# Decoder layer with quantised attention projections and four-bit feed-forward weights

A Trainium2 kernel in raw Bass, and a series of changes to it. Each change is traced through the code, then its result is given.

`make_plan` builds one list of steps, and SP, TensorE, ScalarE, Pool and the Vector engine each walk that list and issue their own parts of it. Semaphores order the engines: `abank_full` and `abank_done` pass `act_bank` between TensorE and ScalarE, `bank_full` and `bank_free` pass the two `dve_bank` tensors, and `pair_full` and `pair_free` pass the halves of `st_bank`. During the 32 attention slots and after them, gather units expand four-bit weights into `w_gu` and `w_down`: TensorE broadcasts zero points and scales from `s_rows` and adds the values to the zero points, ScalarE copies the centred values out (the centring, below), and the Vector engine multiplies. Memory is reused, so `ctx_raw`, the raw context that the `ctx_op` steps quantise, lies in `w_gu[:, 0, 0:3, :]`, where gate weights are written later.

## The inputs

The reference program's inputs, by name, type and shape:

~~~text
x: float32 [2, 256, 512]
ctx_4096: float32 [2, 512, 512]
L0_attn_ln_w: float32 [512]
L0_attn_ln_b: float32 [512]
L0_attn_Wq: float32 [512, 512]
L0_attn_Wk: float32 [128, 512]
L0_attn_Wv: float32 [128, 512]
L0_attn_Wo: float32 [512, 512]
L0_xattn_x1_scale: float32 [1]
L0_xattn_x1_zp: float32 [1]
L0_xattn_x2_scale: float32 [1]
L0_xattn_x2_zp: float32 [1]
L0_ffn_gate_qweight: int32 [64, 1376]
L0_ffn_gate_scales: float32 [4, 1376]
L0_ffn_gate_qzeros: int32 [4, 172]
L0_ffn_gate_g_idx: int32 [512]
L0_ffn_up_qweight: int32 [64, 1376]
L0_ffn_up_scales: float32 [4, 1376]
L0_ffn_up_qzeros: int32 [4, 172]
L0_ffn_up_g_idx: int32 [512]
L0_ffn_down_qweight: int32 [172, 512]
L0_ffn_down_scales: float32 [10, 512]
L0_ffn_down_qzeros: int32 [10, 64]
L0_ffn_down_g_idx: int32 [1376]
~~~

## The kernel

This version passes the check below. Parts that the changes do not touch are left out, as marked.

~~~python
from contextlib import ExitStack
import concourse.bass as bass
from concourse import mybir
F32, BF16, FP16, I32 = mybir.dt.float32, mybir.dt.bfloat16, mybir.dt.float16, mybir.dt.int32
ALU, ACT, AX = mybir.AluOpType, mybir.ActivationFunctionType, mybir.AxisListType
P = 128
B, S, D = 2, 256, 512
TILES = B * S // P
TPB = S // P
DC = D // P
HEADS, KV, DH = 32, 8, 16
REP = HEADS // KV
QKC = (HEADS + KV) * DH // P
WQ, WK, WV = 0, HEADS * DH, (HEADS + KV) * DH
WALL = (HEADS + 2 * KV) * DH
SET = 8
SETS = HEADS // SET
PAIRS = SET // 2
KROWS = 4 * DH + 2
INTER = 1376
FC = -(-INTER // P)
GU, GD = D // P, INTER // P
MAGIC = 12582912.0
QB = 127.0
LN_EPS = 1e-5
ACT_MIN = 1e-5
PIECES = [(0, 512), (512, 512), (1024, INTER - 1024)]
def fwidth(j):
    return min(P, INTER - j * P)
def down_rows(j):
    if j < 8:
        return j, 8
    if j < 10:
        return 1024 + (j - 8), 2
    return 1280, 1
def gather_units():
    return [("gu", (m, c, p)) for p in range(len(PIECES)) for m in (1, 0) for c in range(DC)] + \
           [("down", j) for j in range(FC)]
def post_steps(b):
    return [(k, b) for k in ("attn_max", "attn_round", "attn_T", "attn_proj", "attn_ln", "ln_T", "ctx_mm", "ctx_ln", "x2_T")]
LEAD = 6
SLOTS = B * SETS * PAIRS
DOWN_EARLY = 5
DOWN_CUTS = [(0, 4), (4, 8), (8, FC)]
def spread(steps, first, last):
    return [(first + n * (last - first) // len(steps), step) for n, step in enumerate(steps)]
def W(n):
    return [("warm", n)] if n else []
def make_plan():
    plan = [("const", 0), ("wsum", 0), ("ln1", 0), ("xqT", 0), ("xqT", 1), ("wscale", 0), ("ln1", 1), ("xqT", 2), ("xqT", 3),
            ("weights", 0), ("rowscale", 0), ("rowscale", 1), ("indices", 0)]
    ctx = [("ctx_op", (b, part, k)) for b in range(B) for part in range(2) for k in range(4)]
    for b in range(B):
        for c in (QKC - 1, *range(QKC - 1)):
            plan += [("qk", (b, c))]
            if (b, c) != (0, QKC - 1):
                plan += ctx[:1]
                ctx = ctx[1:]
    plan += [("qk_end", 0)]
    plan += [("v", t) for t in range(TILES)] + [("split", 0), ("ints", 0)]
    maxima = [("max", (s, q, pair)) for s in range(B * SETS) for q in range(TPB) for pair in range(PAIRS)]
    def max_steps(first, last):
        out = []
        for kind, (s, q, pair) in maxima[first:last]:
            out.append((kind, (s, q, pair)))
            if pair == PAIRS - 1:
                out.append(("max_end", (s, q)))
                if q == TPB - 1:
                    out.append(("maxT", s))
        return out
    extra = {z: [] for z in range(SLOTS + 1)}
    gather = gather_units()
    gu, down = gather[:6 * 4], gather[6 * 4:]
    half = SLOTS // B
    for z, step in spread(gu, 0, half) + spread(post_steps(0), half + 2, half + 9) + spread(down[:DOWN_EARLY], half, SLOTS):
        extra[z].append(step)
    ffn = [("ffn", (0, j)) for j in range(FC)]
    for z, step in spread(ffn[:6], half + 10, SLOTS):
        extra[z].append(step)
    ffn = ffn[6:]
    down = down[DOWN_EARLY:]
    lead = max_steps(0, 2 * LEAD)
    plan += lead[:3] + [("onehots", 0)] + lead[3:6] + [("split_end", 0)] + lead[6:9] + ctx[:1] + lead[9:12] + ctx[1:2] + lead[12:] + ctx[2:3]
    ctx = ctx[3:]
    for z in range(SLOTS):
        ms = max_steps(2 * (z + LEAD), 2 * (z + LEAD) + 2)
        plan += ms[:1] + [("st", (z // 2, z % 2))] + ms[1:]
        e = list(extra[z])
        plan += e[:1]
        if z % 2 == 0 and z >= 2:
            plan += [("pv", z // 2 - 1)]
        if z % PAIRS == 1 and z > PAIRS:
            plan += [("norm", z // PAIRS - 1)]
        plan += e[1:]
        if z < 2:
            plan += ctx[:2]
            ctx = ctx[2:]
        if z in (8, 9):
            plan += [("ctx_sum", z - 8)]
    plan += [("pv", SLOTS // 2 - 1), ("norm", B * SETS - 1)]
    post = post_steps(1)
    fill = ffn + down[:2] + [("down_mm", (0, 0, c)) for c in range(2)] + down[2:4] + [("down_mm", (0, 0, 2)), ("down_out", (0, 0))] + \
        [("down_mm", (0, 1, c)) for c in range(3)] + [("down_out", (0, 1))]
    fill = ffn[:] + [down[0], down[1], down[2], down[3], down[4], down[5]]
    for u in range(TPB):
        fill += [("down_mm", (0, u, c)) for c in range(3)] + [("down_out", (0, u))]
    for n, step in enumerate(post):
        k0, k1 = n * len(fill) // len(post), (n + 1) * len(fill) // len(post)
        plan += [step] + fill[k0:k1]
    plan += [("ffn", (1, j)) for j in range(FC)]
    for u in range(TPB):
        plan += [("down_mm", (1, u, c)) for c in range(3)]
    plan += [("down_out", (1, u)) for u in range(TPB)]
    return plan
def decoder_layer(nc, x, ctx, wT, woT, ln_w, ln_b, qscal, gidx, sc_all, zq_all, qg, qu, qd, cst, shifts, out):
    plan = make_plan()
    with ExitStack() as stack:
        def sb(name, shape, dt):
            return stack.enter_context(nc.sbuf_tensor(name, shape, dt))
        def sem(name):
            return stack.enter_context(nc.semaphore(name))
        state = sb("state", [P, TILES, D], F32)
        gb = sb("gb", [P, 2, D], F32)
        attn = gb
        tmp = sb("tmp", [P, TPB, 2, D], F32)
        region_a = sb("region_a", [P, FC * 2 * S], F32)
# ... lines 127 to 151 left out
        ctx_raw = w_gu[:, 0, 0:3, :].rearrange("p c n -> p (c n)")[:, 0:B * DC * D].rearrange(
            "p (b c n) -> p b c n", b=B, c=DC)
        qk_halves = w_up_flat[:, 0:(QKC + 1) * 2 * S // 2].bitcast(FP16).rearrange(
            "p (c a t) -> p c a t", a=2, c=QKC + 1)
        packed = [w_gu[:, m, DC - 1, :].bitcast(I32) for m in range(2)]
        packed_down = sb("packed_down", [P, 3, D], I32)
# ... lines 158 to 164 left out
        onehot = sb("onehot", [P, 19, P], BF16)
        ident = sb("ident", [P, P], F32)
        ident16 = sb("ident16", [P, P], BF16)
        identh = sb("identh", [P, P], FP16)
        ones = sb("ones", [P, P], F32)
        ones16 = sb("ones16", [P, P], BF16)
        rowcode = sb("rowcode", [P, 3, P], F32)
        gix = sb("gix", [P, 19], I32)
        gixf = sb("gixf", [P, 3, 19], F32)
        shift = sb("shift", [P, 3], I32)
        maxT = sb("maxT", [2 * SET, 2, S], FP16)
        small = sb("small", [P, 64], F32)
        stats = sb("stats", [P, TPB, 8], F32)
        mv = sb("mv", [P, TPB, 4], F32)
        rstd = sb("rstd", [P, TPB], F32)
        amax = sb("amax", [P, TPB, 4], F32)
        row_s = sb("row_s", [P, TILES, 4], F32)
        mrow = sb("mrow", [P, TPB, 2, SET], F32)
        mhalf = sb("mhalf", [P, TPB, 2, SET], FP16)
        recip = sb("recip", [P, 2, 2, PAIRS], F32)
        scal = sb("scal", [P, 4], F32)
        gate_act = trig
        diag = probs_flat[:, 0:TILES * P].rearrange("p (u t) -> p u t", u=TILES)
        w_abs = probs_flat[:, DC * D:2 * DC * D].rearrange("p (c n) -> p c n", c=DC)
        def tmp16(u):
            return tmp[:, u, 0, 0:D // 2].bitcast(BF16)
        magic = small[:, 0:1]
        half_neg = small[:, 1:2]
        top, mid = small[:, 2:3], small[:, 3:4]
        inv_n = small[:, 4:8]
        wsum = small[:, 8:12]
        wmean = small[:, 12:16]
        wscale = small[:, 16:20]
        k_fold = small[:, 20:21]
        inv_s = small[:, 24:26]
        off1, off2, ss = small[:, 26:27], small[:, 27:28], small[:, 28:29]
        ss_off1, ss_off2, ss_off12 = small[:, 29:30], small[:, 30:31], small[:, 31:32]
        r_term = small[:, 32:36]
        st_bank = stack.enter_context(nc.psum_tensor("st_bank", [P, 4, 512], F32))
        dve_bank = [stack.enter_context(nc.psum_tensor(f"dve_bank{i}", [P, 512], F32)) for i in range(2)]
        pv_bank = stack.enter_context(nc.psum_tensor("pv_bank", [P, 512], F32))
        act_bank = stack.enter_context(nc.psum_tensor("act_bank", [P, 512], F32))
# ... lines 207 to 240 left out
        scratch = nc.dram_tensor("qk_scratch", [B, QKC + 1, P, 2, S], FP16, kind="Internal").ap()
# ... lines 242 to 248 left out
        def wait_taken(eng, item):
            eng.wait_ge(pair_free[item % 2], item // 2 + 1)
        def wait_exp(eng, n, part):
            wait_taken(eng, st_items["st", (n, part)])
        block = stack.enter_context(nc.Block())
        taken = {}
# ... lines 255 to 260 left out
        def unit_size(unit):
            kind, i = unit
            return (P, PIECES[i[2]][1]) if kind == "gu" else (fwidth(i), D)
        class Ring:
            def __init__(self, slots):
                self.n, self.slots = 0, slots
            def fill(self, eng, free):
                if self.n >= self.slots:
                    eng.wait_ge(free, self.n - self.slots + 1)
                self.n += 1
                return (self.n - 1) % self.slots
            def take(self, eng, full):
                self.n += 1
                eng.wait_ge(full, self.n)
                return (self.n - 1) % self.slots
        class Pairs:
            def __init__(self):
                self.n = 0
            def fill(self, pe):
                if self.n >= 2:
                    pe.wait_ge(pair_free[self.n % 2], self.n // 2)
                self.n += 1
                return (self.n - 1) % 2
            def take(self, eng=None):
                self.n += 1
                if eng is not None:
                    eng.wait_ge(pair_full, self.n)
                return (self.n - 1) % 2
        @block.sync
        def _(sp):
            xt = x.rearrange("b (u p) d -> p (b u) d", p=P)
            sp.dma_start(state[:, 0:TPB, :], xt[:, 0:TPB, :]).then_inc(in_x[0], 16)
            sp.dma_start(gb[:, 0, :], ln_w.partition_broadcast(P)).then_inc(in_gb, 16)
            sp.dma_start(gb[:, 1, :], ln_b.partition_broadcast(P)).then_inc(in_gb, 16)
            sp.dma_start(ident[:, :], cst[:, 0:P]).then_inc(in_cst, 16)
            sp.dma_start(w_raw, wT).then_inc(in_w, 16)
            sp.dma_start(state[:, TPB:, :], xt[:, TPB:, :]).then_inc(in_x[1], 16)
            sp.dma_start(wo_raw, woT).then_inc(in_wo, 16)
            sp.dma_start(trig[:, :, :], cst[:, P:P + 2 * S]).then_inc(in_trig, 16)
            sp.dma_start(scal[:, :], qscal).then_inc(in_s, 16)
            sp.dma_start(shift[:, :], shifts).then_inc(in_s, 16)
            sp.dma_start(gix[:, :], gidx).then_inc(in_s, 16)
            sp.dma_start(zq[96:P, :], zq_all).then_inc(in_sc, 16)
            sp.dma_start(rowcode[:, :, :], cst[:, P + 2 * S:4 * P + 2 * S]).then_inc(in_s, 16)
            halves = 0
            for kind, i in plan:
                if kind == "qk":
                    b, c = i
                    halves += 1
                    sp.wait_ge(halves_ready, halves)
                    n = 2 if c == QKC - 1 else 1
                    sp.dma_start(scratch[b, c:c + n].rearrange("c p a t -> p c (a t)"),
                                 qk_halves[:, c:c + n, :, :].rearrange("p c a t -> p c (a t)")).then_inc(scratch_ready, 16)
                    if halves % QKC == 0:
                        sp.wait_ge(scratch_ready, 16 * halves)
                        for r, a, kc in ((0, 0, QKC - 1), (1, 0, QKC), (2, 1, QKC), (3, 1, QKC - 1)):
                            dst = qk_stack[DH * r:DH * (r + 1), b, :, :]
                            src = scratch[b, :, :, a, :].rearrange("c (j d) t -> d (c j) t", d=DH)
                            sp.dma_start(dst[:, 0:HEADS, :], src[:, 0:HEADS, :]).then_inc(stack_ready[b], 16)
                            sp.dma_start(dst[:, HEADS:, :], src[:, kc * KV:(kc + 1) * KV, :]).then_inc(stack_ready[b], 16)
                if kind == "weights":
                    for b in range(B):
                        sp.dma_start(ctx_raw[:, b, :, :], ctx[:, b, :, :]).then_inc(in_ctx[b], 16)
                if kind == "rowscale" and i == B - 1:
                    sp.wait_ge(w_ready, 2)
                    sp.dma_start(s_f32[0:96, :], sc_all).then_inc(in_sc, 16)
                    sp.dma_start(packed[0], qg).then_inc(in_q, 16)
                    sp.dma_start(packed[1], qu).then_inc(in_q, 16)
                    sp.dma_start(packed_down[:, :, :], qd).then_inc(in_qd, 16)
                if kind == "maxT":
                    s = i
                    sp.wait_ge(abank_done, taken["maxT", s, s])
                    b, h0 = s // SETS, SET * (s % SETS)
                    for a in range(2):
                        sp.dma_start(qk_stack[4 * DH + a:4 * DH + a + 1, b, h0:h0 + SET, :],
                                     maxT[SET * a:SET * (a + 1), s % 2, :]).then_inc(m_stacked[s % 2], 16)
                if kind == "down_out":
                    b, u = i
                    t = TPB * b + u
                    sp.wait_ge(out_ready, t + 1)
                    sp.dma_start(out.rearrange("b (u p) d -> p (b u) d", p=P)[:, t, :],
                                 state[:, t, :]).then_inc(stored, 16)
            sp.wait_ge(stored, 16 * TILES)
        @block.tensor
        def _(pe):
            ring, aring, pairs = Ring(2), Ring(1), Pairs()
            rows = [0]
            def transpose_rows(k):
                rows[0] += 1
                pe.wait_ge(rowq_ready, rows[0])
                aring.fill(pe, abank_done)
                dst = act_bank[:, 0:D // 2].bitcast(BF16)
                src = tmp16(k)
                for c in range(DC):
                    last = pe.transpose(dst[:, c * P:(c + 1) * P], src[:, c * P:(c + 1) * P], ident16[:, :])
                last.then_inc(abank_full, 1)
            for kind, i in plan:
                if kind == "warm":
                    pe.wait_ge(abank_done, aring.n)
                    for _ in range(i):
                        pe.matmul(act_bank[:, 0:P], ones16[:, :], ones16[:, :], start=True, stop=True)
                if kind == "wscale":
                    pe.wait_ge(wsum_ready, 4)
                    k = ring.fill(pe, bank_free)
                    pe.matmul(dve_bank[k][:, 0:4], ones[:, :], wsum, start=True, stop=True).then_inc(bank_full, 1)
                if kind == "xqT":
                    if i == 0:
                        pe.wait_ge(const_ready, 1)
                    transpose_rows(i % TPB)
                if kind == "rowscale":
                    b = i
                    pe.wait_ge(diag_ready, b + 1)
                    k = ring.fill(pe, bank_free)
                    for u in range(TPB):
                        last = pe.matmul(dve_bank[k][:, u * P:(u + 1) * P], ones[:, :], diag[:, TPB * b + u, :], start=True, stop=True)
                    last.then_inc(bank_full, 1)
                if kind == "qk":
                    b, c = i
                    pe.wait_ge(w_ready, 1)
                    pe.wait_ge(abank_done, taken["xqT", TPB * b + TPB - 1, TPB * b + TPB - 1])
                    k = ring.fill(pe, bank_free)
                    for a, w in enumerate((w_q, w_swap)):
# ... lines 383 to 392 left out
                if kind == "ctx_sum":
                    pe.wait_ge(ctx_ready, 2 * (i + 1))
                    k = ring.fill(pe, bank_free)
                    for kc in range(DC):
# ... lines 397 to 408 left out
                if kind == "max":
# ... lines 410 to 414 left out
                    for e in range(2):
                        h = h0 + 2 * pair + e
                        last = pe.matmul(dve_bank[k][:, e * S:(e + 1) * S], qk_stack[0:4 * DH, b, h, q * P:(q + 1) * P],
                                         qk_stack[0:4 * DH, b, HEADS + h // REP, :], start=True, stop=True)
                    last.then_inc(bank_full, 1)
                if kind == "maxT":
                    pe.wait_ge(m_ready, TPB * (i + 1))
                    aring.fill(pe, abank_done)
                    dst = act_bank[:, :].bitcast(FP16)
                    for q in range(TPB):
                        last = pe.transpose(dst[0:2 * SET, q * P:(q + 1) * P],
                                            mhalf[:, q, :, :].rearrange("p a h -> p (a h)"), identh[:, :])
                    last.then_inc(abank_full, 1)
                if kind in ("gu", "down"):
                    if kind == "gu":
                        m, c, piece = i
                        n0, nn = PIECES[piece]
                        col, kk = DC * m + c, P
                        if i == (1, 0, 0):
                            pe.wait_ge(abank_done, taken["onehots", 0, 2])
                            pe.wait_ge(srows_ready, 1)
                            pe.wait_ge(z_ready, 1)
                    else:
                        n0, nn, col, kk = 0, D, 2 * DC + i, fwidth(i)
                    zeros, scales = s_rows[96:P, n0:n0 + nn], s_rows[0:96, n0:n0 + nn]
                    if kind == "down":
                        zeros, scales = (s_rows[rows_, 0:8 * P].rearrange("p (v i) -> p v i", i=P)[:, :, 0:D // 8]
                                         for rows_ in (slice(96, P), slice(0, 96)))
                    n = units.index((kind, i))
                    a = pairs.fill(pe)
                    pe.matmul(st_bank[0:kk, 2 * a, 0:nn], onehot[96:P, col, 0:kk], zeros,
                              start=True, stop=False, tile_position=(96, 0))
                    pe.matmul(st_bank[0:kk, 2 * a + 1, 0:nn], onehot[0:96, col, 0:kk], scales, start=True, stop=True)
                    pe.wait_ge(nib_ready, n + 1)
                    pe.matmul(st_bank[0:kk, 2 * a, 0:nn], ident16[0:kk, 0:kk], nib16[0:kk, n % 2, 0:nn],
                              start=False, stop=True).then_inc(pair_full, 1)
                if kind == "st":
                    n, part = i
                    s, kc = n // TPB, n % TPB
                    b, h0 = s // SETS, SET * (s % SETS)
                    if kc == 0 and part == 0:
                        pe.wait_ge(m_stacked[s % 2], 32 * (s // 2 + 1))
                    a = pairs.fill(pe)
# ... lines 458 to 462 left out
                if kind == "pv":
# ... lines 464 to 466 left out
                    if n == 0:
                        pe.wait_ge(abank_done, taken["v", TILES - 1, TILES - 1])
                    if kc == 0 and s >= 1:
                        pe.wait_ge(oT_ready, s)
# ... lines 471 to 490 left out
                if kind == "attn_proj":
                    for u in range(TPB):
                        t = TPB * i + u
                        pe.wait_ge(w_ready, 2)
                        pe.wait_ge(abank_done, taken["attn_T", i, u])
                        k = ring.fill(pe, bank_free)
                        for kc in range(DC):
# ... lines 498 to 503 left out
                if kind == "ctx_mm":
                    for u in range(TPB):
                        t = TPB * i + u
                        pe.wait_ge(abank_done, taken["ln_T", i, u])
                        k = ring.fill(pe, bank_free)
                        for kc in range(DC):
# ... lines 510 to 525 left out
                if kind == "ffn":
                    b, j = i
                    if j == 0:
                        pe.wait_ge(abank_done, taken["x2_T", b, TPB - 1])
                    if j % 4 == 0:
                        pe.wait_ge(wgu_ready, 2 * DC * (j // 4 + 1))
# ... lines 532 to 538 left out
                if kind == "down_mm":
# ... lines 540 to 557 left out
                    if j1 == FC:
                        last.then_inc(bank_full if b > 0 else down_full, 1)
        @block.scalar
        def _(act):
            aring, pairs = Ring(1), Pairs()
            counts = {"norm": 0}
            def scale_rows(src):
                for u in range(TPB):
                    counts["norm"] += 1
                    act.wait_ge(norm_ready, counts["norm"])
                    act.activation(tmp[:, u, 1, :], src(u), ACT.Copy, scale=amax[:, u, 2:3]).then_inc(scaled_ready, 1)
            def evacuate_rows(t):
                aring.take(act, abank_full)
                act.activation(rowT[:, :, t * P:(t + 1) * P],
                               act_bank[:, 0:D // 2].bitcast(BF16).rearrange("p (c t) -> p c t", c=DC),
                               ACT.Copy).then_inc(abank_done, 1)
            def cast(n):
                kk, nn = unit_size(units[n])
                act.wait_ge(unpacked, n + 1)
                if n >= 2:
                    wait_taken(act, st_items[units[n - 2]])
                act.activation(nib16[0:kk, n % 2, 0:nn], nibbles[0:kk, n % 2, 0:nn], ACT.Copy).then_inc(nib_ready, 1)
            for kind, i in plan:
# ... lines 581 to 588 left out
                if kind == "wscale":
                    act.wait_ge(wscale_ready, 1)
                    for n, (a, e) in enumerate(((WQ, WK), (WK, WV), (WV, WALL))):
                        last = act.activation(w_raw[:, :, a:e], w_raw[:, :, a:e], ACT.Copy, scale=wscale[:, n:n + 1])
                    last.then_inc(w_scaled, 1)
                    act.activation(wo_raw, wo_raw, ACT.Copy, scale=wscale[:, 3:4]).then_inc(w_scaled, 1)
                if kind == "ln1":
                    scale_rows(lambda u: tmp[:, u, 0, :])
                if kind == "xqT":
                    evacuate_rows(i)
                if kind == "qk":
                    b, c = i
                    n = qk_steps.index(i)
                    act.wait_ge(turned_ready, n + 1)
                    if b >= 1:
                        act.wait_ge(scratch_ready, 16 * QKC * b)
                    if c == QKC - 1:
                        act.activation(qk_halves[:, c + 1, 1, :], tmp[:, n % 2, 1, 0:S], ACT.Copy)
                    act.activation(qk_halves[:, c, 0, :], tmp[:, n % 2, 1, 0:S], ACT.Copy).then_inc(high_ready, 1)
                if kind == "v":
                    aring.take(act, abank_full)
                    act.wait_ge(vscale_ready, i // TPB + 1)
                    act.wait_ge(v_cleared, 1)
                    act.activation(v_rows[:, i, :, 0:DH], act_bank[:, 0:P].rearrange("p (g d) -> p g d", g=KV),
                                   ACT.Copy, scale=row_s[:, i, 1:2]).then_inc(abank_done, 1)
                if kind == "ctx_op":
                    b, part, k = i
                    raw, quantised = (m[:, b, 2 * part:2 * part + 2, :] for m in (ctx_raw, ctx_q))
                    if k == 0:
                        act.wait_ge(in_ctx[b], 16)
                        act.wait_ge(const_ready, 2)
                    else:
                        act.wait_ge(ctx_step, 3 * (2 * b + part) + k)
                    if k == 0:
                        act.activation(raw, raw, ACT.Relu, scale=inv_s[:, 1:2], bias=scal[:, 3:4]).then_inc(ctx_step, 1)
                    if k == 1:
                        act.activation(raw, raw, ACT.Identity, bias=magic).then_inc(ctx_step, 1)
                    if k == 2:
                        act.activation(raw, raw, ACT.Relu, scale=-1.0, bias=top).then_inc(ctx_step, 1)
                    if k == 3:
                        act.activation(quantised, raw, ACT.Identity, scale=-1.0, bias=mid).then_inc(ctx_ready, 1)
                if kind == "onehots":
                    for n0 in range(0, 19, 8):
                        aring.take(act, abank_full)
                        n1 = min(19, n0 + 8)
                        act.activation(onehot[:, n0:n1, :],
                                       act_bank[:, :].bitcast(BF16).rearrange("p (k r) -> p k r", r=P)[:, 0:n1 - n0, :],
                                       ACT.Copy).then_inc(abank_done, 1)
                if kind == "split":
                    act.wait_ge(in_sc, 32)
                    act.activation(s_rows[0:32, :], s_f32[0:32, :], ACT.Copy).then_inc(s_split, 1)
                    act.activation(s_part[0:96, :], s_f32[0:96, :], ACT.Copy).then_inc(s_split, 1)
                if kind == "split_end":
                    act.wait_ge(s_rest_ready, 1)
                    act.activation(s_rows[32:64, :], s_rest[32:64, :], ACT.Copy).then_inc(s_split, 1)
                    act.activation(s_part[64:96, :], s_rest[64:96, :], ACT.Copy).then_inc(s_split, 1)
                    cast(0)
                if kind in ("gu", "down"):
                    n = units.index((kind, i))
                    kk, nn = unit_size(units[n])
                    a = pairs.take(act)
                    act.activation(nib16[0:kk, n % 2, 0:nn], st_bank[0:kk, 2 * a, 0:nn], ACT.Copy).then_inc(centred_ready, 1)
                    if n + 1 < len(units):
                        cast(n + 1)
                if kind == "maxT":
                    s = i
                    aring.take(act, abank_full)
                    if s >= 2:
                        act.wait_ge(m_stacked[s % 2], 32 * (s // 2))
                    act.activation(maxT[:, s % 2, :], act_bank[0:2 * SET, 0:S // 2].bitcast(FP16), ACT.Copy).then_inc(abank_done, 1)
                if kind == "st":
                    n, part = i
# ... lines 661 to 677 left out
                if kind == "x2_T":
                    for u in range(TPB):
                        t = TPB * i + u
                        aring.take(act, abank_full)
                        act.activation(x2T[:, :, t * P:(t + 1) * P],
                                       act_bank[:, :].rearrange("p (c t) -> p c t", c=DC), ACT.Copy).then_inc(abank_done, 1)
                if kind == "ffn":
                    b, j = i
# ... lines 686 to 690 left out
                    act.activation(gate_act[0:w, n % 2, :], st_bank[0:w, 2 * a, 0:S], ACT.Tanh,
                                   scale=0.5).then_inc(tanh_ready, 1)
        @block.gpsimd
        def _(pool):
            n = 0
            steps = [0]
            def done(ins):
                steps[0] += 1
                ins.then_inc(pool_step, 1)
                pool.wait_ge(pool_step, steps[0])
            done(pool.memset(v_rows[:, :, :, :], 0.0))
            done(pool.memset(qk_stack[4 * DH:KROWS, :, HEADS:, :], -1.0))
            pool.memset(v_rows[:, :, :, DH:DH + 1], 1.0).then_inc(v_cleared, 1)
            pool.wait_ge(v_cleared, 1)
            pool.wait_ge(const_ready, 1)
            for kind, i in plan:
                if kind in ("ln1", "attn_proj", "ctx_mm") or (kind == "down_out"):
                    for u in range(1 if kind == "down_out" else TPB):
                        u = i[1] if kind == "down_out" else u
                        n += 1
                        pool.wait_ge(var_ready, n)
                        pool.tensor_tensor(rstd[:, u:u + 1], mv[:, u, 2:3], half_neg, ALU.pow).then_inc(rstd_ready, 1)
                        pool.wait_ge(rstd_ready, n)
                if kind == "indices":
                    pool.wait_ge(in_s, 64)
                    f = gixf
                    done(pool.tensor_copy(f[:, 0, :], gix[:, :]))
                    gu_cols, d_cols = slice(0, 2 * DC), slice(2 * DC, 19)
                    for cols, g in ((gu_cols, GU), (d_cols, GD)):
                        done(pool.tensor_scalar(f[:, 1, cols], f[:, 0, cols], 0.0, float(g), ALU.is_lt, ALU.mult))
                    done(pool.tensor_tensor(f[:, 2, :], f[:, 0, :], f[:, 1, :], ALU.add))
                    for cols, g in ((gu_cols, GU), (d_cols, GD)):
                        done(pool.tensor_scalar(f[:, 0, cols], f[:, 2, cols], 0.0, float(g - 1), ALU.max, ALU.min))
                    for k in range(19):
                        done(pool.tensor_scalar(onehotT[:, k, :], rowcode[:, 0 if k < DC else 1 if k < 2 * DC else 2, :],
                                                f[:, 0, k:k + 1], None, ALU.is_equal))
                    pool.sem_inc(onehotT_ready, 1)
                if kind == "split":
                    pool.wait_ge(s_split, 2)
                    pool.tensor_tensor(s_rest[0:96, :], s_f32[0:96, :], s_part[0:96, :], ALU.subtract).then_inc(s_rest_ready, 1)
                    pool.wait_ge(s_rest_ready, 1)
                if kind == "ints":
                    pool.wait_ge(z_ints_ready, 1)
                    z = z_int[96:P, :, :]
                    for dst, src in ((s_rows[96:P, 0:1024].rearrange("p (v i) -> p v i", v=8), z[:, :, 0:128]),
                                     (s_rows[96:P, 1024:1280].rearrange("p (c i r) -> p r c i", c=2, r=4),
                                      z[:, :, 128:160].rearrange("p (r c) i -> p r c i", c=2)),
                                     (s_rows[96:P, 1280:INTER].rearrange("p (i v) -> p v i", v=8), z[:, :, 160:172])):
                        done(pool.tensor_scalar(dst, src, -1.0, -1.0, ALU.mult, ALU.add))
                    pool.sem_inc(z_ready, 1)
                if kind == "split_end":
                    pool.wait_ge(s_split, 4)
                    pool.tensor_tensor(s_rows[64:96, :], s_rest[64:96, :], s_part[64:96, :], ALU.subtract).then_inc(srows_ready, 1)
                    pool.wait_ge(srows_ready, 1)
        @block.vector
        def _(dve):
            ring = Ring(2)
            steps, lns, scaled = [0], [0], [0]
            def link(*instructions):
                for ins in instructions:
                    steps[0] += 1
                    ins.then_inc(dve_step, 1)
                dve.wait_ge(dve_step, steps[0])
            def statistics(tiles):
                link(*[dve.bn_stats(stats[:, t % TPB, 0:6], state[:, t, :]) for t in tiles])
                link(*[dve.bn_aggr(mv[:, t % TPB, 0:2], stats[:, t % TPB, 0:6]) for t in tiles])
                for t in tiles:
                    dve.tensor_scalar(mv[:, t % TPB, 2:3], mv[:, t % TPB, 1:2], LN_EPS, None, ALU.add).then_inc(var_ready, 1)
                lns[0] += len(tiles)
            def normalise(tiles):
                dve.wait_ge(rstd_ready, lns[0])
                link(*[dve.tensor_scalar(state[:, t, :], state[:, t, :], mv[:, t % TPB, 0:1], rstd[:, t % TPB:t % TPB + 1],
                                         ALU.subtract, ALU.mult) for t in tiles])
            def unpack(n):
                kind, i = units[n]
                kk, nn = unit_size(units[n])
                if kind == "gu":
                    m, c, piece = i
                    n0 = PIECES[piece][0]
                    src, amount = packed[m][:, n0:n0 + nn], 4 * c
                else:
                    part = 0 if i < 8 else 1 if i < 10 else 2
                    src, amount = packed_down[0:kk, part, :], 4 * (i - (0, 8, 10)[part])
                dve.tensor_scalar(nibbles[0:kk, n % 2, 0:nn], src, amount, 15, ALU.logical_shift_right,
                                  ALU.bitwise_and).then_inc(unpacked, 1)
            def quantise_rows(tiles, src):
                link(*[dve.tensor_reduce(amax[:, u, 0:1], src(u), AX.X, ALU.max, apply_absolute_value=True) for u in range(TPB)])
                link(*[dve.tensor_scalar(row_s[:, t, 0:1], amax[:, u, 0:1], ACT_MIN, 1.0 / QB, ALU.max, ALU.mult)
                       for u, t in enumerate(tiles)])
            for kind, i in plan:
# ... lines 781 to 788 left out
                if kind == "wscale":
                    k = ring.take(dve, bank_full)
                    link(dve.tensor_tensor(wmean, dve_bank[k][:, 0:4], inv_n, ALU.mult))
                    dve.tensor_scalar(wmean, wmean, 1e-5, None, ALU.max).then_inc(bank_free, 1)
                    dve.wait_ge(bank_free, 1)
                    dve.reciprocal(wscale, wmean).then_inc(wscale_ready, 1)
# ... lines 795 to 801 left out
                    dve.scalar_tensor_tensor(out=ss_off12, in0=ss_off1, scalar=float(D), in1=off2,
                                             op0=ALU.mult, op1=ALU.mult).then_inc(const_ready, 1)
                if kind == "weights":
                    for b in range(B):
# ... lines 806 to 816 left out
                    link(dve.tensor_scalar(wo_q[:, :, :], wo_raw, MAGIC, MAGIC, ALU.add, ALU.subtract))
                    dve.tensor_scalar(wo_q[:, :, :], wo_q[:, :, :], 1.0, -1.0, ALU.min, ALU.max).then_inc(w_ready, 1)
                if kind == "ln1":
                    b = i
# ... lines 821 to 824 left out
                    if b >= 1:
                        dve.wait_ge(abank_done, taken["xqT", TPB * b - 1, TPB * b - 1])
                    link(*[dve.scalar_tensor_tensor(out=tmp[:, u, 1, :], in0=state[:, t, :], scalar=mv[:, u, 0:1],
                                                    in1=gb[:, 0, :], op0=ALU.subtract, op1=ALU.mult)
# ... lines 829 to 849 left out
                if kind in ("qk", "qk_end"):
# ... lines 851 to 870 left out
                    if kind == "qk":
# ... lines 872 to 874 left out
                        dve.tensor_tensor(tmp[:, n % 2, 1, 0:S], rot[:, 0:S], rot[:, S:2 * S], ALU.add).then_inc(turned_ready, 1)
                if kind == "ctx_sum":
                    b = i
                    if b == 0:
                        dve.wait_ge(halves_ready, len(qk_steps))
                    k = ring.take(dve, bank_full)
                    dve.tensor_scalar(corr[:, b, :], dve_bank[k][:, :], ss_off1, ss_off12, ALU.mult, ALU.add).then_inc(bank_free, 1)
                if kind == "ints":
                    dve.wait_ge(in_sc, 32)
                    link(*[dve.tensor_scalar(z_int[96:P, j, :], zq[96:P, :], 4 * j, 15, ALU.logical_shift_right,
                                             ALU.bitwise_and) for j in range(8)])
                    dve.sem_inc(z_ints_ready, 1)
                    dve.wait_ge(in_q, 32)
                    dve.wait_ge(in_qd, 16)
                    link(*[dve.tensor_scalar(packed[m], packed[m], shift[:, 0:1], None, ALU.logical_shift_right) for m in range(2)],
                         dve.tensor_scalar(packed_down[:, 1, :], packed_down[:, 1, :], shift[:, 1:2], None, ALU.logical_shift_right),
                         dve.tensor_scalar(packed_down[:, 2, :], packed_down[:, 2, :], shift[:, 2:3], None, ALU.logical_shift_right))
                if kind == "split_end":
                    unpack(0)
                    unpack(1)
                    dve.wait_ge(scratch_ready, 16 * QKC * B)
                    dve.wait_ge(abank_done, taken["onehots", 0, 2])
                if kind == "max":
                    s, q, pair = i
                    k = ring.take(dve, bank_full)
                    dve.tensor_reduce(mrow[:, q, 0, 2 * pair:2 * pair + 2],
                                      dve_bank[k][:, :].rearrange("p (e k) -> p e k", e=2), AX.X, ALU.max).then_inc(bank_free, 1)
                if kind == "max_end":
                    s, q = i
                    dve.wait_ge(bank_free, ring.n)
                    if s >= 1:
                        dve.wait_ge(abank_done, taken["maxT", s - 1, s - 1])
                    link(dve.tensor_copy(mhalf[:, q, 0, :], mrow[:, q, 0, :]))
                    dve.tensor_tensor(mhalf[:, q, 1, :], mrow[:, q, 0, :], mhalf[:, q, 0, :], ALU.subtract).then_inc(m_ready, 1)
                    dve.wait_ge(m_ready, TPB * s + q + 1)
                if kind in ("gu", "down"):
                    n = units.index((kind, i))
                    kk, nn = unit_size(units[n])
                    if kind == "gu":
                        m, c, piece = i
                        if i == (0, 0, 0):
                            dve.wait_ge(ctx_ready, 2 * B)
                        dst = w_gu[:, m, c, PIECES[piece][0]:PIECES[piece][0] + nn]
                    else:
                        dst = w_down[i][0:kk, :]
                    if kind == "down" and i == DOWN_EARLY:
                        wait_exp(dve, SLOTS // 2 - 1, 0)
                        wait_exp(dve, SLOTS // 2 - 1, 1)
                    item = st_items[kind, i]
                    a = item % 2
                    dve.wait_ge(centred_ready, n + 1)
                    link(dve.tensor_tensor(dst, nib16[0:kk, n % 2, 0:nn], st_bank[0:kk, 2 * a + 1, 0:nn], ALU.mult))
                    dve.sem_inc(pair_free[a], 1)
                    dve.sem_inc(wgu_ready if kind == "gu" else wd_ready, 1)
                    if n + 2 < len(units):
                        unpack(n + 2)
                if kind == "norm":
                    s = i
                    b, h0 = s // SETS, SET * (s % SETS)
# ... lines 934 to 1003 left out
                if kind == "down_out":
# ... lines 1005 to 1012 left out
                    dve.tensor_tensor(row, row, src[:, :].rearrange("p (v i) -> p v i", v=8), ALU.add).then_inc(freed, 1)
                    dve.wait_ge(freed, u + 1 if b == 0 else ring.n)
                    statistics([t])
                    normalise([t])
                    dve.sem_inc(out_ready, 1)
def kernel(**inputs):
# ... lines 1019 to 1022 left out
    def pack(m):
        return np.ascontiguousarray(m.reshape(-1, P, m.shape[1]).transpose(1, 0, 2))
# ... lines 1025 to 1077 left out
    args = [nc.dram_tensor(n, v.shape, mybir.dt.from_np(v.dtype), kind="ExternalInput").ap() for n, v in arrays.items()]
    out = nc.dram_tensor("out", (B, S, D), F32, kind="ExternalOutput").ap()
# ... lines 1080 to 1083 left out
~~~

## The check

Each version is built for the chip and then run in the instruction-level simulator with its race detector on. The run must end, and the outputs must be finite and agree with the reference within bounds. A version can fail by a data race (a PSUM bank conflict among them), a semaphore race, a deadlock, NaN or inf, wrong values, a read of memory that it has not written, or a refusal by the build. The simulator fills memory that was never written with NaN and refuses most reads of bytes that still belong to an earlier tile.

## Change 1, to the kernel above

~~~diff
--- before.py
+++ after.py
@@ -912,8 +912,6 @@
                     kk, nn = unit_size(units[n])
                     if kind == "gu":
                         m, c, piece = i
-                        if i == (0, 0, 0):
-                            dve.wait_ge(ctx_ready, 2 * B)
                         dst = w_gu[:, m, c, PIECES[piece][0]:PIECES[piece][0] + nn]
                     else:
                         dst = w_down[i][0:kk, :]
~~~

The change removes the Vector engine's wait for `ctx_ready` to reach `2 * B` before the unit `(0, 0, 0)` is written into `w_gu`. Two things are to be checked: whether every `ctx_op` step precedes the unit `(0, 0, 0)` in the plan, and whether the wait on `centred_ready` orders each write of `w_gu[:, 0, 0:3, :]` after ScalarE's last access to the bytes of `ctx_raw` beneath it.

The plan holds 16 `ctx_op` steps, ordered by `b`, `part` and `k`. Nine follow `qk` steps, three stand among the `lead` steps, and `ctx[:2]` at `z < 2` puts the last four in slots 0 and 1. `spread(gu, 0, half)` puts unit number n in slot n * 16 // 24. With `for m in (1, 0)` the unit `(0, 0, 0)` is number 4, in slot 2, so all 16 steps precede it.

`ctx_raw` covers 4096 of the 4128 columns of `w_gu[:, 0, 0:3, :]`. The first units to write there are numbers 4, 5 and 6, and `dve.wait_ge(centred_ready, n + 1)` holds them for 5, 6 and 7. ScalarE posts one `centred_ready` per unit, so the fifth comes from an activation queued behind step `(1, 1, 3)`. The Trainium skill's page on PSUM states that ScalarE's queue is strict FIFO and that an engine-attached increment fires on completion. The last read of `raw` is therefore over before the first write.

Verdict: it passes the check.

Result: the version passed the check.

## Change 2, on top of change 1

~~~diff
--- before.py
+++ after.py
@@ -34,7 +34,7 @@
         return 1024 + (j - 8), 2
     return 1280, 1
 def gather_units():
-    return [("gu", (m, c, p)) for p in range(len(PIECES)) for m in (1, 0) for c in range(DC)] + \
+    return [("gu", (m, c, p)) for p in range(len(PIECES)) for m in range(2) for c in range(DC)] + \
            [("down", j) for j in range(FC)]
 def post_steps(b):
     return [(k, b) for k in ("attn_max", "attn_round", "attn_T", "attn_proj", "attn_ln", "ln_T", "ctx_mm", "ctx_ln", "x2_T")]
@@ -80,21 +80,20 @@
     ffn = ffn[6:]
     down = down[DOWN_EARLY:]
     lead = max_steps(0, 2 * LEAD)
-    plan += lead[:3] + [("onehots", 0)] + lead[3:6] + [("split_end", 0)] + lead[6:9] + ctx[:1] + lead[9:12] + ctx[1:2] + lead[12:] + ctx[2:3]
-    ctx = ctx[3:]
+    plan += lead[:3] + [("onehots", 0)] + lead[3:6] + [("split_end", 0)] + lead[6:]
     for z in range(SLOTS):
         ms = max_steps(2 * (z + LEAD), 2 * (z + LEAD) + 2)
-        plan += ms[:1] + [("st", (z // 2, z % 2))] + ms[1:]
+        plan += ms[:1] + [("st", (z // 2, z % 2))] + W(3) + ms[1:] + W(2)
         e = list(extra[z])
-        plan += e[:1]
+        plan += e[:1] + W(2)
         if z % 2 == 0 and z >= 2:
             plan += [("pv", z // 2 - 1)]
         if z % PAIRS == 1 and z > PAIRS:
             plan += [("norm", z // PAIRS - 1)]
-        plan += e[1:]
-        if z < 2:
-            plan += ctx[:2]
-            ctx = ctx[2:]
+        plan += e[1:] + W(2)
+        if z < 7:
+            plan += ctx[:1]
+            ctx = ctx[1:]
         if z in (8, 9):
             plan += [("ctx_sum", z - 8)]
     plan += [("pv", SLOTS // 2 - 1), ("norm", B * SETS - 1)]
@@ -344,7 +343,7 @@
         @block.tensor
         def _(pe):
             ring, aring, pairs = Ring(2), Ring(1), Pairs()
-            rows = [0]
+            rows, wide = [0], [False]
             def transpose_rows(k):
                 rows[0] += 1
                 pe.wait_ge(rowq_ready, rows[0])
@@ -356,9 +355,13 @@
                 last.then_inc(abank_full, 1)
             for kind, i in plan:
                 if kind == "warm":
-                    pe.wait_ge(abank_done, aring.n)
+                    if wide[0]:
+                        pe.wait_ge(abank_done, aring.n)
+                        wide[0] = False
                     for _ in range(i):
-                        pe.matmul(act_bank[:, 0:P], ones16[:, :], ones16[:, :], start=True, stop=True)
+                        pe.matmul(act_bank[:, 384:512], ones16[:, :], ones16[:, :], start=True, stop=True)
+                if kind in ("onehots", "x2_T"):
+                    wide[0] = True
                 if kind == "wscale":
                     pe.wait_ge(wsum_ready, 4)
                     k = ring.fill(pe, bank_free)
@@ -430,7 +433,7 @@
                         m, c, piece = i
                         n0, nn = PIECES[piece]
                         col, kk = DC * m + c, P
-                        if i == (1, 0, 0):
+                        if i == (0, 0, 0):
                             pe.wait_ge(abank_done, taken["onehots", 0, 2])
                             pe.wait_ge(srows_ready, 1)
                             pe.wait_ge(z_ready, 1)
~~~

The change gathers `m = 0` before `m = 1`, moves TensorE's guard to `(0, 0, 0)`, spreads the remaining `ctx_op` steps over `z < 7`, and adds warm matmuls that wait only when `wide[0]` is set. Two things are to be checked: whether warm writes to `act_bank[:, 384:512]` avoid all unread data, and whether every `ctx_op` finishes with its part of `ctx_raw` before `w_gu` units overwrite it.

`act_bank` is `[P, 512]` in fp32, 2048 bytes per partition: one bank. `onehots` sets `wide[0]`; the `W(3)` of slot 0 waits for `abank_done` and clears it. In slot 1 `ms[1:]` ends with `("maxT", 1)`, and the `W(2)` behind it finds `wide[0]` false and skips the wait. ScalarE meanwhile reads `act_bank[0:2 * SET, 0:S // 2]`, partitions 0 to 15 and columns 0 to 127. The warm matmuls write columns 384 to 511 of all partitions. The bytes are disjoint, but the Trainium skill's page on PSUM states that two engines in one bank and quadrant collide whatever the columns. The read can return wrong data.

The second place breaks too. Seven `ctx_op` steps remain for slots 0 to 6, while unit `(0, 2, 0)` in slot 1 overwrites columns 2752 to 3263 of `ctx_raw`, which `(1, 0, 2)` and later steps still use. That write needs the third `centred_ready`, which ScalarE posts after the `maxT` evacuation, so the bank conflict is met first.

Verdict: it fails with a data race.

Result: the version failed with a data race.

~~~text
PsumBankConflict: PSUM bank conflict (core 0): Activation READ(act_bank) and the earlier PE WRITE(act_bank) both use PSUM bank 7, partitions 0-31, and nothing orders them: the earlier instruction is PE instruction #213 and engine Activation is only synchronized with PE instructions through #194. Two engines may not access one 2048-byte PSUM bank within the same 32-partition quadrant at the same time, reads included and whether or not their bytes overlap (here partitions 0-127 on PE and 0-15 on Activation): the bank is one single-ported RAM per partition and the hardware does not arbitrate. On trn2 the NEFF runs to completion and NRT reports TRAINIUM_NC_ERROR_TYPE_PSUM_COLLISION (NRT_EXEC_COMPLETED_WITH_ERR, code 1004), a colliding read can return corrupted data and a colliding Activation or DVE write is mostly dropped; measured for every pairing of a PE write, an Activation read or write and a DVE read or write in one block, clean across quadrants and across banks. Order the two with a semaphore wait, or put them on different banks. (neuron-cc's scheduler fences such pairs, in a pass concourse does not run; Tile serializes the accesses to each PSUM bank.)
[cut]
~~~

## Change 3, on top of change 1

~~~diff
--- before.py
+++ after.py
@@ -34,7 +34,7 @@
         return 1024 + (j - 8), 2
     return 1280, 1
 def gather_units():
-    return [("gu", (m, c, p)) for p in range(len(PIECES)) for m in (1, 0) for c in range(DC)] + \
+    return [("gu", (m, c, p)) for p in range(len(PIECES)) for m in range(2) for c in range(DC)] + \
            [("down", j) for j in range(FC)]
 def post_steps(b):
     return [(k, b) for k in ("attn_max", "attn_round", "attn_T", "attn_proj", "attn_ln", "ln_T", "ctx_mm", "ctx_ln", "x2_T")]
@@ -80,21 +80,20 @@
     ffn = ffn[6:]
     down = down[DOWN_EARLY:]
     lead = max_steps(0, 2 * LEAD)
-    plan += lead[:3] + [("onehots", 0)] + lead[3:6] + [("split_end", 0)] + lead[6:9] + ctx[:1] + lead[9:12] + ctx[1:2] + lead[12:] + ctx[2:3]
-    ctx = ctx[3:]
+    plan += lead[:3] + [("onehots", 0)] + lead[3:6] + [("split_end", 0)] + lead[6:]
     for z in range(SLOTS):
         ms = max_steps(2 * (z + LEAD), 2 * (z + LEAD) + 2)
-        plan += ms[:1] + [("st", (z // 2, z % 2))] + ms[1:]
+        plan += ms[:1] + [("st", (z // 2, z % 2))] + W(3) + ms[1:] + W(2)
         e = list(extra[z])
-        plan += e[:1]
+        plan += e[:1] + W(2)
         if z % 2 == 0 and z >= 2:
             plan += [("pv", z // 2 - 1)]
         if z % PAIRS == 1 and z > PAIRS:
             plan += [("norm", z // PAIRS - 1)]
-        plan += e[1:]
-        if z < 2:
-            plan += ctx[:2]
-            ctx = ctx[2:]
+        plan += e[1:] + W(2)
+        if z < 7:
+            plan += ctx[:1]
+            ctx = ctx[1:]
         if z in (8, 9):
             plan += [("ctx_sum", z - 8)]
     plan += [("pv", SLOTS // 2 - 1), ("norm", B * SETS - 1)]
@@ -430,7 +429,7 @@
                         m, c, piece = i
                         n0, nn = PIECES[piece]
                         col, kk = DC * m + c, P
-                        if i == (1, 0, 0):
+                        if i == (0, 0, 0):
                             pe.wait_ge(abank_done, taken["onehots", 0, 2])
                             pe.wait_ge(srows_ready, 1)
                             pe.wait_ge(z_ready, 1)
~~~

The change gathers `m = 0` before `m = 1`, moves TensorE's guard to `(0, 0, 0)`, spreads the remaining `ctx_op` steps over `z < 7`, and adds warm matmuls to each slot. Two things are to be checked: whether every `ctx_op` finishes with its part of `ctx_raw` before `w_gu` units overwrite it, and whether each warm step's wait for `abank_done` to reach `aring.n` can be met.

The `qk` phase places nine of the 16 `ctx_op` steps, `lead` places none, and slots 0 to 6 take one each: `(1, 0, 1)` in slot 0, `(1, 0, 2)` in slot 1, and so on. With `for m in range(2)` the unit `(0, 2, 0)` is number 2, in slot 1. It writes 512 columns from 2 * 1376 = 2752. The halves of `ctx_raw` for `b = 1` begin at 2048 and 3072, so the unit covers bytes of both.

The Vector engine writes once `centred_ready` reaches 3; the version it starts from has dropped the `ctx_ready` wait. In slot 1 ScalarE issues the third centring, then `cast(3)`, then `(1, 0, 2)`, which rewrites `raw` in place. The awaited increment comes from before that activation, so the two writes to `w_gu` race.

A warm step waits for `aring.n` evacuations, 12 in slot 0 and 13 after `("maxT", 1)`. Each belongs to an earlier plan step whose writes of `act_bank` TensorE has already issued, so these waits are met.

Verdict: it fails with a data race.

Result: the version failed with a data race.

~~~text
RaceCondition: Single-core race (core 0)
WRITE(w_gu) without proper synchronization with prior op WRITE(w_gu) which is Activation instruction #61, but this WRITE is only synchronized with Activation instructions through #59.
Prior Instruction I-1959 : ACT Activation wait:S[ctx_step]>=8 out=[dt.float32@w_gu_set+2048:[[11008, 128], [1, 1024]]] in=[dt.float32@w_gu_set+2048:[[11008, 128], [1, 1024]], dt.float32@small_set+2:[[64, 128], [1, 1]], -1, 0] func=ActivationFunctionType.Relu  update:S[ctx_step]++1
Current Instruction I-2756 : DVE TensorTensor wait:S[centred_ready]>=3 out=[dt.float32@w_gu_set+2752:[[11008, 128], [1, 512]]] in=[dt.bfloat16@nib16_set:[[1024, 128], [1, 512]], dt.float32@st_bank_set+512:[[2048, 128], [1, 512]]] op=AluOpType.mult  update:S[dve_step]++1
~~~

## Change 4, on top of change 1

~~~diff
--- before.py
+++ after.py
@@ -34,7 +34,7 @@
         return 1024 + (j - 8), 2
     return 1280, 1
 def gather_units():
-    return [("gu", (m, c, p)) for p in range(len(PIECES)) for m in (1, 0) for c in range(DC)] + \
+    return [("gu", (m, c, p)) for p in range(len(PIECES)) for m in range(2) for c in range(DC)] + \
            [("down", j) for j in range(FC)]
 def post_steps(b):
     return [(k, b) for k in ("attn_max", "attn_round", "attn_T", "attn_proj", "attn_ln", "ln_T", "ctx_mm", "ctx_ln", "x2_T")]
@@ -91,10 +91,10 @@
             plan += [("pv", z // 2 - 1)]
         if z % PAIRS == 1 and z > PAIRS:
             plan += [("norm", z // PAIRS - 1)]
-        plan += e[1:]
-        if z < 2:
-            plan += ctx[:2]
-            ctx = ctx[2:]
+        plan += e[1:] + W(2)
+        if z < 7:
+            plan += ctx[:1]
+            ctx = ctx[1:]
         if z in (8, 9):
             plan += [("ctx_sum", z - 8)]
     plan += [("pv", SLOTS // 2 - 1), ("norm", B * SETS - 1)]
@@ -430,7 +430,7 @@
                         m, c, piece = i
                         n0, nn = PIECES[piece]
                         col, kk = DC * m + c, P
-                        if i == (1, 0, 0):
+                        if i == (0, 0, 0):
                             pe.wait_ge(abank_done, taken["onehots", 0, 2])
                             pe.wait_ge(srows_ready, 1)
                             pe.wait_ge(z_ready, 1)
~~~

The change gathers `m = 0` before `m = 1`, moves TensorE's guard to `(0, 0, 0)`, spreads the last four `ctx_op` steps over `z < 7`, and adds `W(2)` per slot. Two things are to be checked: whether each `W(2)` writes `act_bank` only after ScalarE has emptied it, and whether the `ctx_op` steps on `ctx_raw[:, 1, 2:4, :]` finish before the unit `(0, 2, 0)` overwrites `w_gu` there.

A warm step runs `pe.wait_ge(abank_done, aring.n)` before its matmuls. `aring.n` is TensorE's count of `act_bank` fills, and ScalarE posts one `abank_done` with each evacuation. In slot 1 `("maxT", 1)` precedes `W(2)`, so the wait covers ScalarE's read of that transpose. The first place holds: the bank is empty when a warm matmul writes it.

`lead` takes the steps `(1, 0, 1)` to `(1, 0, 3)`. The last four now fall one to a slot, from `(1, 1, 0)` in slot 0 to `(1, 1, 3)` in slot 3, and they use columns 3072 to 4095 of `ctx_raw`. With `for m in range(2)` the unit `(0, 2, 0)` is number 2, in slot 2 * 16 // 24 = 1, and writes columns 2752 to 3263, so 192 columns are shared.

The Vector engine's write waits for `centred_ready` to reach 3. In slot 1 ScalarE issues that centring, then `cast(3)`, then the in-place `Identity` of `(1, 1, 1)`. The increment precedes the activation, so both engines write these columns of `w_gu` unordered: a data race.

Verdict: it fails with a data race.

Result: the version failed with a data race.

~~~text
RaceCondition: Single-core race (core 0)
WRITE(w_gu) without proper synchronization with prior op WRITE(w_gu) which is Activation instruction #64, but this WRITE is only synchronized with Activation instructions through #62.
Prior Instruction I-1646 : ACT Activation wait:S[ctx_step]>=10 out=[dt.float32@w_gu_set+3072:[[11008, 128], [1, 1024]]] in=[dt.float32@w_gu_set+3072:[[11008, 128], [1, 1024]], dt.float32@small_set:[[64, 128], [1, 1]], 1, 0] func=ActivationFunctionType.Identity  update:S[ctx_step]++1
Current Instruction I-2436 : DVE TensorTensor wait:S[centred_ready]>=3 out=[dt.float32@w_gu_set+2752:[[11008, 128], [1, 512]]] in=[dt.bfloat16@nib16_set:[[1024, 128], [1, 512]], dt.float32@st_bank_set+512:[[2048, 128], [1, 512]]] op=AluOpType.mult  update:S[dve_step]++1
~~~

## Change 5, to the kernel above

~~~diff
--- before.py
+++ after.py
@@ -34,7 +34,7 @@
         return 1024 + (j - 8), 2
     return 1280, 1
 def gather_units():
-    return [("gu", (m, c, p)) for p in range(len(PIECES)) for m in (1, 0) for c in range(DC)] + \
+    return [("gu", (m, c, p)) for p in range(len(PIECES)) for m in range(2) for c in range(DC)] + \
            [("down", j) for j in range(FC)]
 def post_steps(b):
     return [(k, b) for k in ("attn_max", "attn_round", "attn_T", "attn_proj", "attn_ln", "ln_T", "ctx_mm", "ctx_ln", "x2_T")]
@@ -44,19 +44,10 @@
 DOWN_CUTS = [(0, 4), (4, 8), (8, FC)]
 def spread(steps, first, last):
     return [(first + n * (last - first) // len(steps), step) for n, step in enumerate(steps)]
-def W(n):
-    return [("warm", n)] if n else []
 def make_plan():
     plan = [("const", 0), ("wsum", 0), ("ln1", 0), ("xqT", 0), ("xqT", 1), ("wscale", 0), ("ln1", 1), ("xqT", 2), ("xqT", 3),
             ("weights", 0), ("rowscale", 0), ("rowscale", 1), ("indices", 0)]
-    ctx = [("ctx_op", (b, part, k)) for b in range(B) for part in range(2) for k in range(4)]
-    for b in range(B):
-        for c in (QKC - 1, *range(QKC - 1)):
-            plan += [("qk", (b, c))]
-            if (b, c) != (0, QKC - 1):
-                plan += ctx[:1]
-                ctx = ctx[1:]
-    plan += [("qk_end", 0)]
+    plan += [("qk", (b, c)) for b in range(B) for c in (QKC - 1, *range(QKC - 1))] + [("qk_end", 0)]
     plan += [("v", t) for t in range(TILES)] + [("split", 0), ("ints", 0)]
     maxima = [("max", (s, q, pair)) for s in range(B * SETS) for q in range(TPB) for pair in range(PAIRS)]
     def max_steps(first, last):
@@ -80,8 +71,8 @@
     ffn = ffn[6:]
     down = down[DOWN_EARLY:]
     lead = max_steps(0, 2 * LEAD)
-    plan += lead[:3] + [("onehots", 0)] + lead[3:6] + [("split_end", 0)] + lead[6:9] + ctx[:1] + lead[9:12] + ctx[1:2] + lead[12:] + ctx[2:3]
-    ctx = ctx[3:]
+    ctx = [("ctx_prep", (b, c)) for b in range(B) for c in range(2)]
+    plan += lead[:4] + ctx[:1] + lead[4:8] + ctx[1:2] + lead[8:12] + [("onehots", 0)] + ctx[2:3] + lead[12:] + ctx[3:] + [("split_end", 0)]
     for z in range(SLOTS):
         ms = max_steps(2 * (z + LEAD), 2 * (z + LEAD) + 2)
         plan += ms[:1] + [("st", (z // 2, z % 2))] + ms[1:]
@@ -92,11 +83,8 @@
         if z % PAIRS == 1 and z > PAIRS:
             plan += [("norm", z // PAIRS - 1)]
         plan += e[1:]
-        if z < 2:
-            plan += ctx[:2]
-            ctx = ctx[2:]
-        if z in (8, 9):
-            plan += [("ctx_sum", z - 8)]
+        if z in (2, 3):
+            plan += [("ctx_sum", z - 2)]
     plan += [("pv", SLOTS // 2 - 1), ("norm", B * SETS - 1)]
     post = post_steps(1)
     fill = ffn + down[:2] + [("down_mm", (0, 0, c)) for c in range(2)] + down[2:4] + [("down_mm", (0, 0, 2)), ("down_out", (0, 0))] + \
@@ -355,10 +343,6 @@
                     last = pe.transpose(dst[:, c * P:(c + 1) * P], src[:, c * P:(c + 1) * P], ident16[:, :])
                 last.then_inc(abank_full, 1)
             for kind, i in plan:
-                if kind == "warm":
-                    pe.wait_ge(abank_done, aring.n)
-                    for _ in range(i):
-                        pe.matmul(act_bank[:, 0:P], ones16[:, :], ones16[:, :], start=True, stop=True)
                 if kind == "wscale":
                     pe.wait_ge(wsum_ready, 4)
                     k = ring.fill(pe, bank_free)
@@ -430,7 +414,7 @@
                         m, c, piece = i
                         n0, nn = PIECES[piece]
                         col, kk = DC * m + c, P
-                        if i == (1, 0, 0):
+                        if i == (0, 0, 0):
                             pe.wait_ge(abank_done, taken["onehots", 0, 2])
                             pe.wait_ge(srows_ready, 1)
                             pe.wait_ge(z_ready, 1)
@@ -611,22 +595,19 @@
                     act.wait_ge(v_cleared, 1)
                     act.activation(v_rows[:, i, :, 0:DH], act_bank[:, 0:P].rearrange("p (g d) -> p g d", g=KV),
                                    ACT.Copy, scale=row_s[:, i, 1:2]).then_inc(abank_done, 1)
-                if kind == "ctx_op":
-                    b, part, k = i
+                if kind == "ctx_prep":
+                    b, part = i
                     raw, quantised = (m[:, b, 2 * part:2 * part + 2, :] for m in (ctx_raw, ctx_q))
-                    if k == 0:
-                        act.wait_ge(in_ctx[b], 16)
-                        act.wait_ge(const_ready, 2)
-                    else:
-                        act.wait_ge(ctx_step, 3 * (2 * b + part) + k)
-                    if k == 0:
-                        act.activation(raw, raw, ACT.Relu, scale=inv_s[:, 1:2], bias=scal[:, 3:4]).then_inc(ctx_step, 1)
-                    if k == 1:
-                        act.activation(raw, raw, ACT.Identity, bias=magic).then_inc(ctx_step, 1)
-                    if k == 2:
-                        act.activation(raw, raw, ACT.Relu, scale=-1.0, bias=top).then_inc(ctx_step, 1)
-                    if k == 3:
-                        act.activation(quantised, raw, ACT.Identity, scale=-1.0, bias=mid).then_inc(ctx_ready, 1)
+                    act.wait_ge(in_ctx[b], 16)
+                    n = 3 * (2 * b + part)
+                    act.wait_ge(const_ready, 2)
+                    act.activation(raw, raw, ACT.Relu, scale=inv_s[:, 1:2], bias=scal[:, 3:4]).then_inc(ctx_step, 1)
+                    act.wait_ge(ctx_step, n + 1)
+                    act.activation(raw, raw, ACT.Identity, bias=magic).then_inc(ctx_step, 1)
+                    act.wait_ge(ctx_step, n + 2)
+                    act.activation(raw, raw, ACT.Relu, scale=-1.0, bias=top).then_inc(ctx_step, 1)
+                    act.wait_ge(ctx_step, n + 3)
+                    act.activation(quantised, raw, ACT.Identity, scale=-1.0, bias=mid).then_inc(ctx_ready, 1)
                 if kind == "onehots":
                     for n0 in range(0, 19, 8):
                         aring.take(act, abank_full)
@@ -893,6 +874,7 @@
                     unpack(0)
                     unpack(1)
                     dve.wait_ge(scratch_ready, 16 * QKC * B)
+                    dve.wait_ge(ctx_ready, 2 * B)
                     dve.wait_ge(abank_done, taken["onehots", 0, 2])
                 if kind == "max":
                     s, q, pair = i
@@ -912,8 +894,6 @@
                     kk, nn = unit_size(units[n])
                     if kind == "gu":
                         m, c, piece = i
-                        if i == (0, 0, 0):
-                            dve.wait_ge(ctx_ready, 2 * B)
                         dst = w_gu[:, m, c, PIECES[piece][0]:PIECES[piece][0] + nn]
                     else:
                         dst = w_down[i][0:kk, :]
~~~

The change gathers `m = 0` first, merges `ctx_op` steps into `ctx_prep` steps before `split_end`, moves the `ctx_ready` wait there, delays `onehots`, advances `ctx_sum` and drops the warm code, which no step of the plan used. Two things are to be checked: whether `ctx_ready` reaches `2 * B` without a cycle and before any write over `ctx_raw`, and whether `abank_done` counts still match `act_bank` uses with `onehots` after the first `maxT`.

Each of the four `ctx_prep` steps increments `ctx_ready` once, in the activation that reads `raw` last. Within a step n is 0, 3, 6 or 9 and each step adds three to `ctx_step`, so every activation after a step's first waits for the one before it. All four stand before `("split_end", 0)`. On the way ScalarE needs `in_ctx`, `const_ready`, TensorE's `onehots` output and the `maxT` transposes, which need `m_ready` from `max_end`; the Vector engine passes its part of these before `split_end`. Its wait there for `2 * B` = 4 closes no cycle, and unit `(0, 0, 0)` follows in its queue.

TensorE and ScalarE walk one plan, so their `Ring(1)` counts move together: `("maxT", 0)` becomes use 9 and `onehots` uses 10 to 12. SP looks its threshold up by step, as `taken["maxT", s, s]`. TensorE's first unit also waits for `srows_ready`; Pool posts it after `s_split` reaches 4, which ScalarE completes in `split_end`, behind the `onehots` evacuations. `ctx_sum` waits for `ctx_ready` 2 and 4, both posted.

Verdict: it passes the check.

Result: the version passed the check.

## Change 6, on top of change 5

~~~diff
--- before.py
+++ after.py
@@ -83,8 +83,11 @@
         if z % PAIRS == 1 and z > PAIRS:
             plan += [("norm", z // PAIRS - 1)]
         plan += e[1:]
-        if z in (2, 3):
-            plan += [("ctx_sum", z - 2)]
+        if z < 2:
+            plan += ctx[:2]
+            ctx = ctx[2:]
+        if z in (8, 9):
+            plan += [("ctx_sum", z - 8)]
     plan += [("pv", SLOTS // 2 - 1), ("norm", B * SETS - 1)]
     post = post_steps(1)
     fill = ffn + down[:2] + [("down_mm", (0, 0, c)) for c in range(2)] + down[2:4] + [("down_mm", (0, 0, 2)), ("down_out", (0, 0))] + \
@@ -99,7 +102,22 @@
     for u in range(TPB):
         plan += [("down_mm", (1, u, c)) for c in range(3)]
     plan += [("down_out", (1, u)) for u in range(TPB)]
-    return plan
+    return split_units(plan)
+def split_units(plan):
+    out, late = [], []
+    for step in plan:
+        if step[0] in ("gu", "down"):
+            out += late + [("pre", step)]
+            late = [step]
+        elif step[0] in ("max", "norm", "attn_max", "attn_proj", "ctx_mm"):
+            out += [step] + late
+            late = []
+        elif step[0] in ("st", "ffn", "down_mm"):
+            out += late + [step]
+            late = []
+        else:
+            out += [step]
+    return out
 def decoder_layer(nc, x, ctx, wT, woT, ln_w, ln_b, qscal, gidx, sc_all, zq_all, qg, qu, qd, cst, shifts, out):
     plan = make_plan()
     with ExitStack() as stack:
@@ -162,9 +180,9 @@
         shift = sb("shift", [P, 3], I32)
         maxT = sb("maxT", [2 * SET, 2, S], FP16)
         small = sb("small", [P, 64], F32)
-        stats = sb("stats", [P, TPB, 8], F32)
-        mv = sb("mv", [P, TPB, 4], F32)
-        rstd = sb("rstd", [P, TPB], F32)
+        stats = sb("stats", [P, TILES, 8], F32)
+        mv = sb("mv", [P, TILES, 4], F32)
+        rstd = sb("rstd", [P, TILES], F32)
         amax = sb("amax", [P, TPB, 4], F32)
         row_s = sb("row_s", [P, TILES, 4], F32)
         mrow = sb("mrow", [P, TPB, 2, SET], F32)
~~~

The change adds slices of `ctx` to the plan at `z < 2`, moves `ctx_sum` to slots 8 and 9, reorders gather units through `split_units`, and widens `stats`, `mv` and `rstd`. Two things are to be checked: whether the order from `split_units` keeps all engines' `Pairs` and `Ring` counts in agreement, and whether every `ctx_prep` in the plan finds `ctx_raw` not yet overwritten by `w_gu` units.

`make_plan` returns `split_units(plan)`, and each engine loops over that one list. A unit is held in `late` and released before the next unit is held. `st`, `ffn` and `down_mm` release it in front of themselves, so units keep their places among the other users of `st_bank`. The `Pairs` and `Ring` counts agree.

The version it starts from places `ctx[:1]`, `ctx[1:2]`, `ctx[2:3]` and `ctx[3:]` before `split_end` without shortening `ctx`. The added `ctx[:2]` at `z < 2` therefore repeats all four `ctx_prep` steps, when `ctx_step` already stands at 12. In the second `(0, 0)` step n is 0, and `act.wait_ge(ctx_step, n + 1)` asks for 1, true before the new `Relu` has run. The `Identity` reads `raw` unordered with that `Relu`'s write: a data race on `w_gu`.

Unit `(0, 0, 0)` also precedes this step and puts its product in columns 0 to 511 of `raw`. That conflict is unordered too, but `Relu` and `Identity` are neighbours in one queue and are likely met first.

Verdict: it fails with a data race.

Result: the version failed with a data race.

~~~text
RaceCondition: Single-core race (core 0)
READ(w_gu) without proper synchronization with prior op WRITE(w_gu) which is Activation instruction #61, but this READ is only synchronized with Activation instructions through #57.
Prior Instruction I-1543 : ACT Activation wait:S[const_ready]>=2 out=[dt.float32@w_gu_set:[[11008, 128], [1, 1024]]] in=[dt.float32@w_gu_set:[[11008, 128], [1, 1024]], dt.float32@scal_set+3:[[4, 128], [1, 1]], dt.float32@small_set+25:[[64, 128], [1, 1]], 0] func=ActivationFunctionType.Relu  update:S[ctx_step]++1
Current Instruction I-1545 : ACT Activation wait:S[ctx_step]>=1 out=[dt.float32@w_gu_set:[[11008, 128], [1, 1024]]] in=[dt.float32@w_gu_set:[[11008, 128], [1, 1024]], dt.float32@small_set:[[64, 128], [1, 1]], 1, 0] func=ActivationFunctionType.Identity  update:S[ctx_step]++1
~~~
